# A change to a kernel

A Trainium2 kernel in raw Bass for eight cores. Each change is traced through the code before it is run; then its result is given, and at the end why.

## The inputs

From the reference program:

~~~python
kernel_name = 'mk_xattn_ffn_d4_seqx_r8_1b7636'
~~~

The reference program's inputs, by name, type and shape, before any split over the cores:

~~~text
x: float32 [8, 128, 128]
ctx_1024: float32 [8, 128, 128]
L0_xattn_in_proj_w: float32 [384, 128]
L0_xattn_in_proj_b: float32 [384]
L0_xattn_out_w: float32 [128, 128]
L0_xattn_out_b: float32 [128]
L0_ffn_ln_gamma: float32 [128]
L0_ffn_ln_beta: float32 [128]
L0_ffn_abel_w: float32 [128, 128]
L0_ffn_abel_b: float32 [128]
L0_ffn_moe_gate_w: float32 [128, 8]
L0_ffn_moe_gate_b: float32 [8]
L0_ffn_ew1: float32 [8, 128, 256]
L0_ffn_eb1: float32 [8, 256]
L0_ffn_ew2: float32 [8, 256, 128]
L0_ffn_eb2: float32 [8, 128]
L0_ffn_gens: float32 [3, 128, 128]
L0_ffn_gc_w: float32 [256, 1]
L0_ffn_gc_b: float32 [1]
L1_xattn_Wq: float32 [128, 128]
L1_xattn_bq: float32 [128]
L1_xattn_Wk: float32 [128, 128]
L1_xattn_bk: float32 [128]
L1_xattn_Wv: float32 [128, 128]
L1_xattn_bv: float32 [128]
L1_xattn_Wo: float32 [128, 128]
L1_xattn_bo: float32 [128]
L1_xattn_w1: float32 [64, 3]
L1_xattn_b1: float32 [64]
L1_xattn_w2: float32 [64, 64]
L1_xattn_b2: float32 [64]
L1_xattn_w3: float32 [1, 64]
L1_xattn_b3: float32 [1]
L1_ffn_w1: float32 [8, 512, 128]
L1_ffn_w2: float32 [8, 128, 256]
L1_ffn_router_w: float32 [8, 128]
L2_xattn_Wq: float32 [128, 128]
L2_xattn_Wk: float32 [128, 128]
L2_xattn_Wv: float32 [128, 128]
L2_xattn_Wo: float32 [128, 128]
L2_ffn_w_gate: float32 [512, 128]
L2_ffn_w_up: float32 [512, 128]
L2_ffn_w_down: float32 [128, 512]
L3_xattn_Wq: float32 [128, 512]
L3_xattn_Wkv: float32 [128, 1024]
L3_xattn_null_kv: float32 [2, 64]
L3_xattn_ln_q_g: float32 [512]
L3_xattn_ln_q_b: float32 [512]
L3_xattn_ln_out_g: float32 [512]
L3_xattn_ln_out_b: float32 [512]
L3_xattn_Wout: float32 [512, 128]
L3_ffn_gate_w: float32 [128, 8]
L3_ffn_gate_b: float32 [8]
L3_ffn_w1: float32 [8, 128, 512]
L3_ffn_b1: float32 [8, 512]
L3_ffn_w2: float32 [8, 512, 128]
L3_ffn_b2: float32 [8, 128]
~~~

## The kernel

This version passes the check below. Parts that the changes do not touch are left out, as marked.

~~~python
import concourse.bass as bass
from concourse import mybir
from contextlib import ExitStack
CORES = 8
T, D = 128, 128
NH, HD = 16, 8
GR, HG = 4, 4
E = 8
EPS = 1e-5
NEG = -1.0e30
LOG_T_MIN, LOG_T_MAX = -2.302585092994046, 2.302585092994046
LN2 = 0.6931471805599453
LOG_SCALE = -1.5 * LN2
MAGIC = 1.5 * 2.0 ** 23
LH, LD = 8, 64
INNER = LH * LD
BLOCKS = INNER // 128
SQUARINGS = 4
ROOT = 177.0 ** 0.5
X3 = 2.0 / 3.0
X1, X2 = X3 * (1 + ROOT) / 88, X3 * (1 + ROOT) / 352
X4, X5 = (-271 + 29 * ROOT) / (315 * X3), 11 * (-1 + ROOT) / (1260 * X3)
X6, X7 = 11 * (-9 + ROOT) / (5040 * X3), (89 - ROOT) / (5040 * X3 ** 2)
# ... lines 24 to 39 stand in the diff
def places(cols):
    at, out = 0, {}
    for name, width in cols.items():
        out[name] = (at, width)
        at += width
    return out, at
CONST_AT, CONST_N = places(CONST_COLS)
PARAM_AT, PARAM_N = places(PARAM_COLS)
ROW_AT, ROW_N = places(ROW_COLS)
def build(nc, x_in, ctx_in, gens_in, consts_in, params_in, rows_in, moe0_in, moe1_in, moe2_in, out):
    fp32, bf16, f32r, u32 = mybir.dt.float32, mybir.dt.bfloat16, mybir.dt.float32r, mybir.dt.uint32
    ALU, ACT, AX = mybir.AluOpType, mybir.ActivationFunctionType, mybir.AxisListType
    moe_in = [moe0_in, moe1_in, moe2_in]
    HG_SCALE = HD ** -0.5
    ctx = ExitStack()
    with ctx:
        def sb(name, shape, dt=fp32):
# ... lines 57 to 60 left out
        ctxT = sb("ctxT", [D, T])
# ... lines 62 to 75 left out
        gen, gen2, lift, mid, high, scaled, pw = [early[:, k].rearrange("p (a g n) -> p a g n", a=2, g=3) for k in range(7)]
# ... lines 77 to 81 left out
        def par(name, lo=0, n=None):
            at, width = PARAM_AT[name]
            return params[:, at + lo:at + (width if n is None else lo + n)]
# ... lines 85 to 104 left out
        V = sb("V", [T, 3, D])
# ... lines 106 to 185 left out
        bank = [ctx.enter_context(nc.psum_tensor(f"bank{i}", [128, 512], fp32)) for i in range(8)]
        xnT_at, q_at, oT_at, lg_at = slice(0, 128), slice(128, 256), slice(256, 384), slice(384, 384 + E)
        x_loaded, ctx_loaded, consts_loaded, masks_loaded, gens_loaded, rows_loaded, stored = [sem(n) for n in (
            "x_loaded", "ctx_loaded", "consts_loaded", "masks_loaded", "gens_loaded", "rows_loaded", "stored")]
        params_loaded = [sem(f"params_loaded{i}") for i in range(len(LOADS))]
# ... lines 191 to 194 left out
        x_ready, mv_ready, xn_ready, xnT_ps, xnT_ready = [sem(n) for n in (
            "x_ready", "mv_ready", "xn_ready", "xnT_ps", "xnT_ready")]
        kv_ps, k_ready, km_ready, v_ready = [sem(n) for n in ("kv_ps", "k_ready", "km_ready", "v_ready")]
        q_ps, q_ready, s_ps, max_ready, st_ps, exp_ready, av_done, oT_ready, out_ps = [
            sem(n) for n in ("q_ps", "q_ready", "s_ps", "max_ready", "st_ps", "exp_ready", "av_done",
                             "oT_ready", "out_ps")]
# ... lines 201 to 204 left out
        gen_ps, gen2_ready, lift_ready, mid_ready, pw_summed, pw_turned, pw_ready, sq_ps, sq_ready = [sem(n) for n in (
            "gen_ps", "gen2_ready", "lift_ready", "mid_ready", "pw_summed", "pw_turned", "pw_ready", "sq_ps", "sq_ready")]
# ... lines 207 to 238 left out
        TURN = {0: 1, 1: 2, 2: 3, 3: 4, 4: 5, 6: 6, 7: 7}
# ... lines 240 to 256 left out
        def _(sp):
            def load_params(n):
                first, last = LOADS[n]
                lo, hi = PARAM_AT[first][0], sum(PARAM_AT[last])
                sp.dma_start(params[:, lo:hi], params_in[:, lo:hi]).then_inc(params_loaded[n], 16)
            def load_output_weights(K):
                lo = PARAM_AT[f"l{K}_wo"][0]
                by_tile = params_in[:, lo:lo + D].rearrange("(r s d) n -> s r d n", r=GR, s=HG)
                for s in range(HG):
                    sp.dma_start(wo_by_tile[TILE * s:TILE * (s + 1), K], by_tile[s]).then_inc(wo_loaded[K], 16)
            def load_experts(m):
                for i in range(E // EXPERTS_PER_LOAD):
                    e = slice(EXPERTS_PER_LOAD * i, EXPERTS_PER_LOAD * (i + 1))
                    place, to = experts_of([moe0, moe1, moe2][m], m), e
                    if m == 2 and i >= E // EXPERTS_PER_LOAD // 2:
                        sp.wait_ge(down_ps, E)
                        place, to = experts_of(moe0, 2), slice(e.start - E // 2, e.stop - E // 2)
                    sp.dma_start(place[:, to, :], moe_in[m][:, e, :]).then_inc(moe_loaded[m][i], 16)
            sp.dma_start(x[:], x_in).then_inc(x_loaded, 16)
# ... lines 276 to 283 stand in the diff
            load_output_weights(0)
            load_params(2)
            load_params(3)
            load_experts(0)
            sp.dma_start(consts[:, masks:CONST_N], consts_in[:, masks:CONST_N]).then_inc(masks_loaded, 16)
            load_experts(1)
            load_output_weights(1)
            load_output_weights(2)
            load_params(4)
            load_params(5)
            load_experts(2)
            sp.wait_ge(x_ready, 8)
            sp.dma_start(out, x[:]).then_inc(stored, 16)
            sp.wait_ge(stored, 16)
        @block.gpsimd
        def _(pool):
            steps = [0]
            def link(ins):
# ... lines 302 to 321 left out
            def value_columns(K):
                pool.wait_ge(v_ready, K + 1)
                if K:
                    pool.wait_ge(av_done, K)
                nc.gpsimd.tensor_copy(head_columns[:, :, :, 0:HD], V[:, K].rearrange("p (r s d) -> p r s d", r=GR, s=HG)).then_inc(vz_ready, 1)
# ... lines 327 to 350 left out
            pool.wait_ge(gens_loaded, 16)
            idt3 = ident.unsqueeze(1).broadcast_to([128, 3, 128])
            link(nc.gpsimd.tensor_scalar(scaled[:, 0], gen[:, 0], X5 / X4 * SCALED, 0.0, ALU.mult, ALU.add))
            link(nc.gpsimd.tensor_tensor(high[:, 0], scaled[:, 0], idt3, ALU.add))
            nc.gpsimd.tensor_scalar(scaled[:, 1], gen[:, 0], SCALED, 0.0, ALU.mult, ALU.add)
# ... lines 356 to 363 left out
            pool.wait_ge(params_loaded[1], 16)
            nc.gpsimd.tensor_scalar(gammac[:], par("ln_gamma"), (1.0 + EPS) ** -0.5, None, ALU.mult).then_inc(gamma_made, 1)
# ... lines 366 to 380 left out
            pool.wait_ge(params_loaded[2], 16)
            for a, gain in enumerate((1.0 / (T * T), -1.0 / T, 1.0 / ((T - 1) * T))):
                nc.gpsimd.tensor_scalar(w1f[:, a], par("t_w1", 64 * a, 64), gain, None, ALU.mult).then_inc(w1_made, 1)
            nc.gpsimd.tensor_scalar(bqs[:], par("l1_bq"), HG_SCALE, None, ALU.mult).then_inc(w1_made, 1)
            deviation(2)
            pool.wait_ge(sq_ready, SQUARINGS + 2)
            nc.gpsimd.memset(Bd, 0.0).then_inc(bd_made, 1)
            pool.wait_ge(null_ready, 1)
            nc.gpsimd.tensor_tensor(nullpart, km[:, 3].unsqueeze(2).broadcast_to([128, BLOCKS, LD]),
                                    par("null_v").unsqueeze(1).broadcast_to([128, BLOCKS, LD]), ALU.mult).then_inc(null_made, 1)
# ... lines 391 to 393 left out
            linear_context()
            deviation(4)
            pool.wait_ge(params_loaded[5], 16)
            nc.gpsimd.tensor_tensor(gwo, par("l3_wo").rearrange("p (j d) -> p j d", j=BLOCKS),
                                    par("lno_g").unsqueeze(2).broadcast_to([128, BLOCKS, D]), ALU.mult).then_inc(gwo_made, 1)
            deviation(5)
            deviation3(0)
            deviation3(1)
            deviation(7)
        @block.scalar
        def _(act):
            copy = lambda dst, src: nc.scalar.activation(dst, src, ACT.Copy)
            def norm_turned(n):
                act.wait_ge(xnT_ps, TURN[n])
                src = bank[4][:, xnT_at]
                if n in (3, 7):
                    copy(rstd_row[:], src).then_inc(centred_ready, 1)
                else:
                    copy(xnT[:, n], src).then_inc(xnT_ready, 1)
            def keys_values(K, ps):
                act.wait_ge(kv_ps, K + 2)
                if K == 1:
                    act.wait_ge(params_loaded[2], 16)
                if K == 2:
                    copy(kT[:, K], bank[ps][:, 0:128]).then_inc(k_ready, 1)
                else:
                    nc.scalar.activation(kT[:, K], bank[ps][:, 0:128], ACT.Identity, bias=par(f"l{K}_bk"),
                                         accum_out=ksum[:]).then_inc(k_ready, 1)
                values_copied(K, ps)
            def values_copied(K, ps):
                copy(V[:, K], bank[ps][:, 128:256]).then_inc(v_ready, 1)
            def attention(K):
                if K != 1:
                    norm_turned(2 * K)
                src = bank[4][:, q_at]
                if K:
                    act.wait_ge(rstd_ps, RSTD_ROWS[2 * K])
                    copy(rstd_row[:], bank[RSTD_BANKS[2 * K]][:, 0:T]).then_inc(rstd_row_ready, 1)
                else:
                    act.wait_ge(q_ps, 1)
                if K == 1:
                    keys_values(2, 3)
                    act.wait_ge(q_scaled, 1)
                    act.wait_ge(w1_made, 4)
                    nc.scalar.activation(qT[:, 0], qscaled[:], ACT.Identity, bias=bqs[:],
                                         accum_out=qsum[:]).then_inc(q_ready, 1)
                    linear_keys()
                    for r in range(GR):
                        act.wait_ge(negF_ready, r + 1)
# ... lines 443 to 451 left out
                    for k in range(2):
                        act.wait_ge(mlp_ps, k + 1)
                        nc.scalar.activation(tmlp[:, k, :], bank[2][0:64, NH * k:NH * (k + 1)], ACT.Gelu,
                                             bias=par(f"t_b{k + 1}")[0:64]).then_inc(mlp_ready, 1)
                    act.preload_act_table(ACT.Exp)
                    act.wait_ge(logt_ready, 1)
                    act.wait_ge(ones_made, 2)
                    act.wait_ge(st_ps, 2 * GR)
                    nc.scalar.activation(tinv[:], logt[:], ACT.Exp, scale=-1.0, bias=log_gain[:]).then_inc(tinv_ready, 1)
                    act.wait_ge(tinv_ready, 1)
                    for h in range(HG):
                        nc.scalar.activation(Ex[:, T * h:T * (h + 1)], bank[ST_BANKS[1][0]][:, T * h:T * (h + 1)], ACT.Exp,
                                             scale=tinv[:, h:h + 1]).then_inc(head_exp_ready, 1)
                    for r in range(1, GR):
                        cols = slice(HG * T * r, HG * T * (r + 1))
                        act.wait_ge(ein_ready, r)
                        last = nc.scalar.activation(Ex[:, cols], Ein[:, cols], ACT.Exp)
                        last.then_inc(exp_ready, 2 if r == 1 else 1)
                    act.wait_ge(ctx_ps, 1)
                    for s in range(2):
                        rr = slice(64 * s, 64 * s + 64)
# ... lines 473 to 483 stand in the diff
                    for r in range(GR):
                        act.wait_ge(st_ps, GR * K + r + 1)
                        if K and r == 0:
                            act.wait_ge(av_done, K)
                        nc.scalar.activation(Ex[:, HG * T * r:HG * T * (r + 1)], bank[ST_BANKS[K][r]][:], ACT.Exp,
                                             scale=HG_SCALE).then_inc(exp_ready, 1)
                    if K == 0:
                        act.preload_act_table(ACT.Gelu)
            def squared_half(k, a):
                act.wait_ge(sq_ps, 2 * k + a + 1)
                return copy(pws[(k + 1) % 2][:, a], bank[6 + a][:, 0:384].rearrange("p (g n) -> p g n", g=3))
            def linear_keys():
                act.wait_ge(kmax_ready, 3)
                for j in range(BLOCKS):
                    nc.scalar.activation(EkT[:, j], bank[6][:, T * j:T * (j + 1)], ACT.Exp, bias=km[:, 1, j:j + 1],
                                         accum_out=km[:, 2, j:j + 1])
                nc.scalar.activation(km[:, 3], km[:, 0], ACT.Exp).then_inc(ekT_ready, 1)
            def experts(m):
                if m:
                    norm_turned([1, 3, 7][m])
                def router():
                    act.wait_ge(gap_ready, m + 1)
                    if m == 1:
                        nc.scalar.activation(pr[:], lg[:, 1], ACT.Exp, bias=sm[:, 1, 0:1],
                                             accum_out=sm[:, 1, 1:2]).then_inc(gap_done, 1)
                    else:
                        nc.scalar.activation(sm[:, m, 1:2], sm[:, m, 0:1], ACT.Tanh, scale=0.5).then_inc(gap_done, 1)
                if m == 0:
                    router()
                for e in range(E):
                    if m != 1 and e == 3:
                        act.wait_ge(wT_ps, 1 if m == 0 else 2)
                        if m == 0:
                            copy(late_wgt[:], bank[4][:, 0:2 * T])
                        copy(wT[:], bank[4][0:E, oT_at]).then_inc(wT_ready, 1)
                    src = up_at(m, e)
                    act.wait_ge(up_ps, E * m + e + 1)
                    if e >= RING:
                        act.wait_ge(down_ps, E * m + e - RING + 1)
                    if m == 1:
                        nc.scalar.activation(hg[:, e % RING], src[:, 0:256], ACT.Tanh, scale=0.5).then_inc(tanh_gate, 1)
                    else:
                        bias_at = sum(MOE_W[m][:2])
                        for c in range(CHUNKS[m]):
                            last = nc.scalar.activation(hs[:, e % RING, 128 * c:128 * (c + 1)], src[:, 128 * c:128 * (c + 1)],
                                                        ACT.Gelu, bias=expert(m, e)[:, bias_at + c:bias_at + c + 1])
                        last.then_inc(h_ready, 1)
                    if m == 0 and e == 0:
                        squared_half(0, 0)
                        squared_half(0, 1).then_inc(sq_ready, 1)
                        act.wait_ge(abel_ps, 1)
                        nc.scalar.activation(abel[:, 0], bank[5][:, 0:128], ACT.Gelu).then_inc(abel_ready, 1)
                    if m == 0 and e == 1:
                        squared_half(1, 0).then_inc(turn_ready, 1)
                    if m == 0 and e == 2:
                        squared_half(1, 1).then_inc(sq_ready, 1)
                    if m and e == 0:
                        router()
                    if m == 1 and 2 <= e < 5:
                        act.wait_ge(params_loaded[4], 16)
                        nc.scalar.activation(weights_scaled[e - 2], par(("l2_wg", "l2_wu", "l2_wd")[e - 2]), ACT.Abs,
                                             accum_out=wabs[:, e - 2:e - 1]).then_inc(wabs_ready, 1)
                if m == 1:
                    act.wait_ge(wsc_ready, 1)
                    act.wait_ge(ones_made, 3)
                    for k in range(3):
                        nc.scalar.activation(weights_scaled[k], par(("l2_wg", "l2_wu", "l2_wd")[k]), ACT.Identity, bias=magic[:],
                                             scale=wsc[:, 1, k:k + 1]).then_inc(wscaled, 1)
                if m == 0:
                    act.wait_ge(yT_ps, 1)
                    copy(yT[:], bank[4][:, xnT_at]).then_inc(yT_ready, 1)
# ... lines 555 to 563 left out
                act.preload_act_table(ACT.Exp)
                act.wait_ge(scale_ready, 1)
                nc.scalar.activation(hr[:, HALVES[1]], hh[:, HALVES[1]], ACT.Identity, bias=magic[:],
                                     scale=hsc[:, 2:3]).then_inc(hr_other, 1)
            def linear_attention():
                norm_turned(6)
                act.wait_ge(lno_ps, 1)
                copy(lno, bank[6][:, 0:256].rearrange("p (k n) -> p k n", k=2)).then_inc(lno_ready, 1)
                for i, c in enumerate(HALVES):
                    act.wait_ge(qs_ready, i + 1)
                    nc.scalar.activation(qe[:, c], qs[:, c], ACT.Exp).then_inc(qe_ready, 1)
                for i, c in enumerate(HALVES):
                    act.wait_ge(qeT_ps, i + 1)
                    copy(qeT.rearrange("p j t -> p (j t)")[:, c], bank[QET_BANKS[i]][:, c]).then_inc(qeT_ready, 1)
                for i, c in enumerate(HALVES):
                    act.wait_ge(o3T_ps, i + 1)
                    copy(o3T.rearrange("p j t -> p (j t)")[:, c], bank[O3T_BANKS[i]][:, c]).then_inc(o3T_ready, 1)
                act.preload_act_table(ACT.Gelu)
            act.preload_act_table(ACT.Exp)
            attention(0)
            keys_values(1, 2)
            act.wait_ge(pw_turned, 1)
            copy(pw[:, 1], bank[7][:, 0:384].rearrange("p (g n) -> p g n", g=3)).then_inc(pw_ready, 1)
            experts(0)
            act.wait_ge(v3_ps, 1)
            copy(V3, bank[7][:]).then_inc(v3_ready, 1)
            attention(1)
            experts(1)
            attention(2)
            bit_ffn()
            linear_attention()
            experts(2)
        @block.vector
        def _(dve):
            steps = [0]
            def link(ins):
                steps[0] += 1
                ins.then_inc(dchain, 1)
                dve.wait_ge(dchain, steps[0])
            def signal(ins):
                steps[0] += 1
                ins.then_inc(dchain, 1)
                return steps[0]
            mask = mask4[:].unsqueeze(2).broadcast_to([128, HG, T])
            def layer_norm(n):
                src = out_of(n // 2) if n in (1, 3, 5) else x[:]
                link(nc.vector.bn_stats(bn[:], src))
                link(nc.vector.bn_aggr(mv[:, n], bn[:]))
                if n == 6:
                    nc.vector.tensor_scalar(xn[:, n], x[:], mv[:, n, 0:1], None, ALU.subtract).then_inc(xn_ready, 1)
                    link(nc.vector.tensor_scalar(ve3[:, 2:3], mv[:, n, 1:2], EPS, EPS, ALU.add, ALU.mult))
                    return
                if n == 5:
                    nc.vector.tensor_scalar(xn[:, n], src, mv[:, n, 0:1], None, ALU.subtract).then_inc(xn_ready, 1)
                    nc.vector.tensor_scalar(veps[:, n:n + 1], mv[:, n, 1:2], EPS, None, ALU.add).then_inc(veps_ready, 1)
                    return
                shift = EPS ** 2 / (1.0 + EPS) if n == 1 else EPS
                nc.vector.tensor_scalar(veps[:, n:n + 1], mv[:, n, 1:2], shift, None, ALU.add).then_inc(veps_ready, 1)
                if n == 1:
                    nc.vector.tensor_scalar(veps[:, 8:9], mv[:, 1, 1:2], EPS, None, ALU.add).then_inc(mv_ready, 1)
                    residual(0)
                    series_sum()
                if n in (2, 3, 4, 7):
                    nc.vector.tensor_scalar(xn[:, n], src, mv[:, n, 0:1], None, ALU.subtract).then_inc(xn_ready, 1)
                    if n == 3:
                        residual(1)
                    if n in (3, 7):
                        dve.wait_ge(rstd_ps, RSTD_ROWS[n])
                        dve.wait_ge(centred_ready, 1 if n == 3 else 2)
                        nc.vector.tensor_tensor(xnT[:, n], rstd_row[:], bank[RSTD_BANKS[n]][:, 0:T],
                                                ALU.mult).then_inc(xnT_ready, 1)
                    return
                dve.wait_ge(rstd_ready, n + 1 if n < 6 else n)
                nc.vector.tensor_scalar(xn[:, n], src, mv[:, n, 0:1], rstd[:, n:n + 1], ALU.subtract,
                                        ALU.mult).then_inc(xn_ready, 1)
            def series_fourth():
                dve.wait_ge(gens_loaded, 16)
                dve.wait_ge(gen2_ready, 2)
                nc.vector.scalar_tensor_tensor(flat(lift), flat(gen), X1 / (X2 * SCALED), flat(gen2), ALU.mult,
                                               ALU.add).then_inc(lift_ready, 1)
            def series_eighth():
                dve.wait_ge(gen_ps, 3)
# ... lines 646 to 650 left out
            def series_sum():
                dve.wait_ge(gen_ps, 4)
                dve.wait_ge(low_summed, 1)
                nc.vector.scalar_tensor_tensor(pw[:, 0], bank[6][:, 0:384].rearrange("p (g n) -> p g n", g=3), X4 * FOURTH,
                                               pw[:, 0], ALU.mult, ALU.add).then_inc(pw_summed, 1)
            def squared(k, a=0):
# ... lines 657 to 667 left out
                last.then_inc(sq_ready, 1)
            def rotation_step(k):
                dve.wait_ge(sq_ps, 2 * SQUARINGS + k)
                nc.vector.tensor_copy([rot23, rot][k][:, 0:D], bank[6][:, 0:128]).then_inc(sq_ready, 1)
                if k == 1:
                    dve.wait_ge(sq_ready, SQUARINGS + 2)
                    nc.vector.scalar_tensor_tensor(gjunk[:, 1], rot[:, 0:D], 1.0, par("gc_m"), ALU.mult, ALU.mult,
                                                   accum_out=rot[:, D:D + 1]).then_inc(sq_ready, 1)
            def attention(K):
# ... lines 677 to 681 left out
                if K:
                    if K == 1:
                        dve.wait_ge(xnT_ps, TURN[2])
                        nc.vector.tensor_copy(xnT[:, 2], bank[4][:, xnT_at]).then_inc(xnT_ready, 1)
# ... lines 686 to 721 left out
            def masked_keys():
                dve.wait_ge(params_loaded[0], 16)
                dve.wait_ge(kv_ps, 1)
                for masked in (Kmr, Km):
                    nc.vector.scalar_tensor_tensor(masked[:].rearrange("p (s t) -> p s t", s=HG),
                                                   bank[3][:, 0:128].unsqueeze(1).broadcast_to([D, HG, T]), par("l0_bk"), mask,
# ... lines 728 to 771 left out
            def linear_key_maxima():
                dve.wait_ge(kT3_ps, 1)
                dve.wait_ge(params_loaded[3], 16)
                nc.vector.tensor_reduce(km[:, 0], bank[6][:].rearrange("p (j t) -> p j t", j=BLOCKS), AX.X,
                                        ALU.max).then_inc(kmax_ready, 1)
            def linear_key_shift():
                dve.wait_ge(kmax_ready, 1)
                link(nc.vector.tensor_tensor(km[:, 0], km[:, 0], par("null_k"), ALU.max))
                nc.vector.tensor_scalar(km[:, 1], km[:, 0], -1.0, None, ALU.mult).then_inc(kmax_ready, 1)
                dve.wait_ge(kmax_ready, 2)
                nc.vector.tensor_tensor(km[:, 0], par("null_k"), km[:, 1], ALU.add).then_inc(kmax_ready, 1)
# ... lines 783 to 787 left out
            def experts(m):
                layer_norm([1, 3, 7][m])
                if m == 0:
                    dve.wait_ge(xnT_ps, TURN[1])
                    dve.wait_ge(gamma_made, 1)
                    nc.vector.tensor_scalar(xnT[:, 1], bank[4][:, xnT_at], gammac[:], par("ln_beta"), ALU.mult,
                                            ALU.add).then_inc(xnT_ready, 1)
# ... lines 795 to 804 left out
                if m == 0:
                    dve.wait_ge(abel_ready, 1)
                    link(nc.vector.scalar_tensor_tensor(gjunk[:, 0], abel[:, 0], 1.0, par("gc_a"), ALU.mult, ALU.mult,
                                                        accum_out=gz[:, 0:1]))
                    nc.vector.tensor_scalar(gz[:, 1:2], gz[:, 0:1], par("gc_b"), 0.5, ALU.add, ALU.mult).then_inc(gz_ready, 1)
# ... lines 810 to 871 left out
            def gate_scores(m):
# ... lines 873 to 878 left out
                else:
                    link(nc.vector.tensor_tensor(lg[:, m], src, par("l0_gate_b" if m == 0 else "l3_gate_b"), ALU.add))
# ... lines 881 to 972 left out
            def linear_attention():
                layer_norm(6)
                dve.wait_ge(params_loaded[5], 16)
# ... lines 976 to 982 left out
                for i, c in enumerate(HALVES):
                    last = nc.vector.scalar_tensor_tensor(qg[:, 0, c], bank[i][:, c], mv3[:, 0, 0:1], par("lnq_g")[:, c],
# ... lines 985 to 987 left out
                normed = [signal(nc.vector.scalar_tensor_tensor(qg[:, 1, c], qg[:, 0, c], rs3[:, 0:1], par("lnq_b")[:, c], ALU.mult,
# ... lines 989 to 1021 left out
            dve.wait_ge(params_loaded[1], 16)
# ... lines 1023 to 1030 left out
        def _(pe):
            mm = nc.tensor.matmul
            def keys_values(K, ps):
                wk, wv = par(f"l{K}_wk"), par(f"l{K}_wv")
                mm(bank[ps][:, 0:128], wk, ctxT[:], start=True, stop=True)
                mm(bank[ps][:, 128:256], ctxT[:], wv, start=True, stop=True).then_inc(kv_ps, 1)
            def turn_norm(n):
                pe.wait_ge(xn_ready, n + 1)
                nc.tensor.transpose(bank[4][:, xnT_at], xn[:, n], ident).then_inc(xnT_ps, 1)
            def scale_row(n):
                pe.wait_ge(rstd_ready, n + 1 if n < 6 else n)
                mm(bank[RSTD_BANKS[n]][:, 0:T], rstd[:, n:n + 1].broadcast_to([T, D]), ident, start=True,
                   stop=True).then_inc(rstd_ps, 1)
            def attention(K):
                g = GR * K
                turn_norm(2 * K)
                if K == 0:
                    keep_clock(EARLY_FILL)
                    pe.wait_ge(ctx_loaded, 16)
                    pe.wait_ge(params_loaded[0], 16)
                    mm(bank[3][:, 0:128], par("l0_wk"), ctxT[:], start=True, stop=True).then_inc(kv_ps, 1)
                else:
# ... lines 1053 to 1064 stand in the diff
                    causal_turned(2)
                def scores(r):
                    rr = slice(32 * r, 32 * r + 32)
                    dst = bank[S_BANKS[K][r]]
                    left, right = (qT[:, 0], Km) if K == 1 else (qTr, Kmr)
                    mm(dst[:], left[rr], right[rr], start=K < 2, stop=True).then_inc(s_ps, 1)
                def scores_turned(*groups):
                    for s in range(HG):
                        cols = slice(T * s, T * (s + 1))
                        for r in groups:
                            rr = slice(32 * r, 32 * r + 32)
                            mm(bank[ST_BANKS[K][r]][:, cols], Km[rr, cols], qT[rr, K // 2], start=K < 2 and s == 0,
                               stop=True, skip_group_check=True)
                def less_maxima(r):
                    if K == 1:
                        pe.wait_ge(negF_ready, r + 1)
                    else:
# ... lines 1082 to 1108 left out
                if K == 1:
# ... lines 1110 to 1129 left out
                    mm(hidden, w1f[:, 1], negF[:], start=False, stop=False)
                    pe.wait_ge(feat_ready, 2)
                    mm(hidden, w1f[:, 2], F[:, 2], start=False, stop=True).then_inc(mlp_ps, 1)
                    pe.wait_ge(mlp_ready, 1)
                    mm(bank[2][0:64, NH:2 * NH], par("t_w2")[0:64], tmlp[:, 0], start=True, stop=True).then_inc(mlp_ps, 1)
                    mm(bank[3][:, 0:NH], ones[0:1], par("t_b3")[0:1].broadcast_to([1, NH]), start=True, stop=False)
                    pe.wait_ge(mlp_ready, 2)
                    mm(bank[3][:, 0:NH], par("t_w3")[0:64], tmlp[:, 1], start=False, stop=True).then_inc(mlp_ps, 1)
                    pe.wait_ge(ek_ready, 1)
                    pe.wait_ge(v3_ready, 1)
                    for j in range(BLOCKS):
                        cols = slice(128 * j, 128 * (j + 1))
                        last = mm(bank[6][:, cols], Ek[:, cols], V3[:, cols], start=True, stop=True)
                    last.then_inc(ctx_ps, 1)
                    for r in range(GR):
                        values(r)
                elif K == 0:
# ... lines 1147 to 1154 stand in the diff
                    pe.wait_ge(gen2_ready, 1)
                    for k in range(3):
                        last = nc.tensor.transpose(bank[7][:, 128 * k:128 * (k + 1)], gen2[:, 0, k, :], ident)
                    last.then_inc(gen_ps, 1)
                    less_maxima(0)
                    less_maxima(1)
                    scores_turned(2, 3)
                    less_maxima(2)
                    less_maxima(3)
                    for r in range(GR):
                        values(r)
                    pe.wait_ge(lift_ready, 1)
                    product(gen2, lift, 6).then_inc(gen_ps, 1)
                else:
                    pe.wait_ge(q_ready, 4)
                    pe.wait_ge(km_ready, 5)
                    for r in range(GR):
                        scores(r)
                    pe.wait_ge(q_ready, 5)
                    causal_turned(3)
                    scores_turned(*range(GR))
# ... lines 1176 to 1183 left out
                if K < 2:
                    pe.wait_ge(rows_loaded, 16)
                    pe.wait_ge(params_loaded[1], 16)
                    mm(out_of(K), par(f"l{K}_bv").broadcast_to([D, T]), par(f"l{K}_wo"), start=True, stop=False)
# ... lines 1188 to 1200 left out
            def keep_clock(n, ps=7):
                for _ in range(n):
                    mm(bank[ps][:, 0:128], ones[:], ones[:], start=True, stop=True)
            def linear_keys():
                pe.wait_ge(params_loaded[3], 16)
                for j in range(BLOCKS):
                    last = mm(bank[6][:, T * j:T * (j + 1)], par("l3_wk", 128 * j, 128), ctxT[:], start=True, stop=True)
                last.then_inc(kT3_ps, 1)
            def linear_values():
                pe.wait_ge(params_loaded[3], 16)
                mm(bank[7][:], ctxT[:], par("l3_wv"), start=True, stop=True).then_inc(v3_ps, 1)
            def product_half(left, right, ps, a):
                for k in range(3):
                    last = mm(bank[ps + a][:, 128 * k:128 * k + 128], left[:, 1 - a, k, :], right[:, a, k, :], start=True,
                              stop=True)
                return last
            def product(left, right, ps):
                product_half(left, right, ps, 0)
                return product_half(left, right, ps, 1)
            def squaring(k, halves=(0,)):
                power = pws[k % 2]
                if k:
                    pe.wait_ge(sq_ready, k)
                else:
                    pe.wait_ge(pw_ready, 1)
                if k < SQUARINGS - 1:
                    for a in halves:
                        product_half(power, power, 6, a).then_inc(sq_ps, 1)
                else:
                    for a, i in ((1, 0), (1, 1), (0, 2)):
                        last = mm(bank[6 + a][:, 128 * i:128 * i + 128], power[:, 1 - a, i, :], power[:, a, i, :], start=True,
                                  stop=True)
                    last.then_inc(sq_ps, 1)
            def turned(k):
                pe.wait_ge(turn_ready, k)
                for i in range(3):
                    last = nc.tensor.transpose(bank[7][:, 128 * i:128 * (i + 1)], pws[(k + 1) % 2][:, 0, i, :], ident)
                last.then_inc(sq_ps, 1)
            def rotation_step(k):
                pe.wait_ge(sq_ready, SQUARINGS + k)
                mm(bank[6][:, 0:128], pw[:, 1, 1 - k, :], pw[:, 0, 2, :] if k == 0 else rot23[:], start=True,
                   stop=True).then_inc(sq_ps, 1)
            def experts(m):
                n = [1, 3, 7][m]
                if m == 0:
                    pe.wait_ge(pw_summed, 1)
                    for i in range(3):
                        last = nc.tensor.transpose(bank[7][:, 128 * i:128 * (i + 1)], pw[:, 0, i, :], ident)
                    last.then_inc(pw_turned, 1)
                turn_norm(n)
                if m:
                    if m == 1:
                        pe.wait_ge(ctx_copied, 2)
                    scale_row(n)
                    keep_clock(1)
                pe.wait_ge(xnT_ready, TURN[n])
                w1 = MOE_W[m][0]
                def router():
                    mm(bank[4][:, lg_at], xnT[:, n], par(["l0_gate", "l1_gate", "l3_gate"][m]), start=True,
                       stop=True).then_inc(lg_ps, 1)
                if m == 0:
                    router()
                def abelian():
                    mm(bank[5][:, 0:128], ones[0:1, 0:T], row("abel_b"), start=True, stop=False)
                    mm(bank[5][:, 0:128], xnT[:, n], par("abel_w"), start=False, stop=True).then_inc(abel_ps, 1)
                def up(e):
                    ring = len(UP_RING[m])
                    if e % EXPERTS_PER_LOAD == 0:
                        pe.wait_ge(moe_loaded[m][e // EXPERTS_PER_LOAD], 16)
                    if e >= ring:
                        pe.wait_ge(h_ready, E * m + e - ring + 1)
                    for c in range(w1 // 128):
                        cols = slice(128 * c, 128 * (c + 1))
                        last = mm(up_at(m, e)[:, cols], expert(m, e)[:, cols], xnT[:, n], start=True, stop=True)
                    last.then_inc(up_ps, 1)
                def down(e):
                    if m == 0 and e == E - 1:
                        pe.wait_ge(sq_ready, SQUARINGS)
                    else:
                        ring = 2 if m == 0 else len(DOWN_BANKS[m])
                        if e >= ring:
# ... lines 1282 to 1293 left out
                        for i in range(2):
                            mm(bank[4][:, T * i:T * (i + 1)], wgt[:, 0, LATE + i:LATE + i + 1].broadcast_to([T, D]), ident,
                               start=True, stop=True)
                    nc.tensor.transpose(bank[4][0:E, oT_at], wgt[:, m], ident).then_inc(wT_ps, 1)
                def second_biases():
                    pe.wait_ge(wT_ready, 1 if m == 0 else 2)
                    mm(bank[5][:, 0:D], wT[:], par("l0_b2" if m == 0 else "l3_b2")[0:E], start=True, stop=True).then_inc(bias_ps, 1)
                lag = LAG[m]
                for t in range(E + lag):
                    if t < E:
                        up(t)
                    if m and t == 0:
                        router()
                    if m != 1 and t == (2 if m == 0 else 3):
                        router_turned()
                    if m != 1 and t == 4:
                        second_biases()
                    if t >= lag:
                        down(t - lag)
                    if m == 0 and t == 0:
                        squaring(0, (0, 1))
                        abelian()
                    elif m == 0 and t < 2 * SQUARINGS - 2:
                        squaring((t + 1) // 2) if t % 2 else turned(t // 2)
                    elif m == 0 and t < 2 * SQUARINGS:
                        rotation_step(t - (2 * SQUARINGS - 2))
                    if m == 1 and t == 6:
                        pe.wait_ge(wabs_ready, 3)
                        mm(bank[4][:, 0:3], ones[:], wabs[:], start=True, stop=True).then_inc(wtot_ps, 1)
                if m == 0:
                    pe.wait_ge(y_ready, 1)
                    nc.tensor.transpose(bank[4][:, xnT_at], acc[:, (LATE - 1) % 2], ident).then_inc(yT_ps, 1)
                    pe.wait_ge(sq_ready, SQUARINGS + 3)
                    for i in range(2):
                        pe.wait_ge(late_ready, i + 1)
                        mm(bank[5][:, 128:129 + D], late_yT[:, i], rot[:], start=i == 0, stop=False)
                    pe.wait_ge(yT_ready, 1)
                    mm(bank[5][:, 128:129 + D], yT[:], rot[:], start=False, stop=True).then_inc(r_ps, 1)
            def bit_ffn():
                pe.wait_ge(xq_ready, 1)
                nc.tensor.transpose(bank[4][:].bitcast(bf16)[:, 0:T], xq[:], identb[:]).then_inc(xqT_ps, 1)
# ... lines 1335 to 1352 left out
            def linear_attention():
                turn_norm(6)
                keep_clock(2)
                pe.wait_ge(params_loaded[5], 16)
                pe.wait_ge(xnT_ready, TURN[6])
                for i, c in enumerate(HALVES):
                    mm(bank[i][:, c], xnT[:, 6], par("l3_wq")[:, c], start=True, stop=True).then_inc(q3_ps, 1)
                pe.wait_ge(gwo_made, 1)
                for j in range(BLOCKS):
                    mm(bank[6][:, 0:128], par("lno_b", j, 1).broadcast_to([128, T]), par("l3_wo", 128 * j, 128),
# ... lines 1363 to 1396 left out
            pe.wait_ge(params_loaded[2], 16)
            keys_values(1, 2)
# ... lines 1399 to 1401 left out
            keys_values(2, 3)
# ... lines 1403 to 1420 left out
def kernel(**inputs):
# ... lines 1422 to 1441 left out
    p["l0_bq"], p["l0_bk"], p["l0_bv"] = col(b[0:D]), col(b[D:2 * D]), col(b[2 * D:])
# ... lines 1443 to 1445 left out
    p["gc_a"], p["gc_m"], p["gc_b"] = wide(g["L0_ffn_gc_w"][:D]), wide(g["L0_ffn_gc_w"][D:]), wide(g["L0_ffn_gc_b"])
# ... lines 1447 to 1454 left out
    p["l1_gate"] = g["L1_ffn_router_w"].T
    p["l2_wg"], p["l2_wu"], p["l2_wd"] = g["L2_ffn_w_gate"].T, g["L2_ffn_w_up"].T, chunks(g["L2_ffn_w_down"].T)
    p["l3_wq"], p["l3_wk"], p["l3_wv"] = g["L3_xattn_Wq"], g["L3_xattn_Wkv"][:, :INNER], g["L3_xattn_Wkv"][:, INNER:]
    p["l3_wo"] = chunks(g["L3_xattn_Wout"])
    nk, nv = g["L3_xattn_null_kv"][0], g["L3_xattn_null_kv"][1]
    p["null_k"], p["null_v"] = col(np.concatenate([nk] * LH)), wide(nv)
# ... lines 1461 to 1463 left out
    p["l0_b2"], p["l3_b2"] = pad(g["L0_ffn_eb2"]), pad(g["L3_ffn_b2"])
# ... lines 1465 to 1482 left out
    shared = dict(
        gens_in=np.stack([gens, gens.transpose(0, 2, 1)]).transpose(2, 0, 1, 3),
# ... lines 1485 to 1497 left out
~~~

## The check

Each version is built for the chip and then run in the instruction-level simulator with its race detector on. The run must end, and the outputs must be finite and agree with the reference within bounds. A version can fail by a data race, a semaphore race, a deadlock, NaN or inf, wrong values, a read of memory that it has not written, or a refusal by the build. The simulator fills memory that was never written with NaN and refuses most reads of bytes that still belong to an earlier tile. The race detector takes semaphore waits and drains, with what follows from them, as order. Queue order serves between TensorE's matmuls and transposes, except in the row-tile case below; on another engine it does not order a compute instruction's write after an earlier compute instruction's read, whatever the distance. It also counts as data races, when nothing orders them, two engines on one PSUM bank and 32-partition quadrant, reads included; two matmuls from different row tiles of one tiling mode into one bank and quadrant; and two Pool instructions in which different Q7 cores both read or both write the same 16 partitions, the cores being counted from each operand's start partition. A wait on an engine's compute instruction covers its earlier compute instructions. Most reads of SBUF or PSUM bytes last written under another tensor's name are refused, padding included.

## Change 1, to the kernel above

~~~diff
--- before.py
+++ after.py
@@ -24,16 +24,16 @@
 Y2 = (857 - 58 * ROOT) / 630
 CONST_COLS = dict(iota8=8, ind16=16, causal_q=128, causal_k=128)
 PARAM_COLS = dict(
-    l0_wq=128, l0_wk=128, l0_bq=1, l0_bk=1, l0_wv=128,
+    l0_wk=128, l0_bk=1, l0_wq=128, l0_bq=1, l0_wv=128,
     l0_bv=1, l0_wo=128, ln_gamma=1, ln_beta=1, abel_w=128, l0_gate=8, l0_gate_b=8, l0_b2=128, gc_a=128, gc_m=128, gc_b=1,
     l1_wq=128, l1_wk=128, l1_wv=128, l1_wo=128, l1_bq=1, l1_bk=1, l1_bv=1,
     t_w1=192, t_b1=1, t_w2=64, t_b2=1, t_w3=128, t_b3=1, l1_gate=8,
     l2_wq=128, l2_wk=128, l2_wv=128, l2_wo=128, l3_wk=512, l3_wv=512, null_k=4, null_v=64,
     l2_wg=512, l2_wu=512, l2_wd=512,
     l3_wq=512, l3_wo=512, lnq_g=512, lnq_b=512, lno_g=4, lno_b=4, l3_gate=8, l3_gate_b=8, l3_b2=128)
-LOADS = [("l0_wq", "l0_bk"), ("l0_bv", "gc_b"), ("l1_wq", "l1_gate"), ("l2_wq", "null_v"), ("l2_wg", "l2_wd"),
-         ("l3_wq", "l3_b2"), ("l0_wv", "l0_wv")]
-FIRST_VALUES = 6
+LOADS = [("l0_wk", "l0_bk"), ("l0_bv", "gc_b"), ("l1_wq", "l1_gate"), ("l2_wq", "null_v"), ("l2_wg", "l2_wd"),
+         ("l3_wq", "l3_b2"), ("l0_wv", "l0_wv"), ("l0_wq", "l0_bq")]
+FIRST_VALUES, FIRST_QUERIES = 6, 7
 ROW_COLS = dict(l0_bo=128, l1_bo=128, abel_b=128)
 MOE_W = [(256, 256, 2), (512, 256, 0), (512, 512, 4)]
 EXPERTS_PER_LOAD = 2
@@ -276,8 +276,9 @@
             masks = CONST_AT["causal_q"][0]
             sp.dma_start(ctxT[:], ctx_in).then_inc(ctx_loaded, 16)
             load_params(0)
+            load_params(FIRST_QUERIES)
+            sp.dma_start(gen, gens_in).then_inc(gens_loaded, 16)
             load_params(FIRST_VALUES)
-            sp.dma_start(gen, gens_in).then_inc(gens_loaded, 16)
             sp.dma_start(rows[:], rows_in).then_inc(rows_loaded, 16)
             load_params(1)
             sp.dma_start(consts[:, 0:masks], consts_in[:, 0:masks]).then_inc(consts_loaded, 16)
@@ -473,11 +474,11 @@
                         copy(Bs[rr], bank[6][rr].rearrange("p (j e) -> p j e", j=BLOCKS)[:, :, rr]).then_inc(ctx_copied, 1)
                 else:
                     if K == 0:
-                        act.wait_ge(params_loaded[0], 16)
+                        act.wait_ge(params_loaded[FIRST_QUERIES], 16)
                         nc.scalar.activation(qTr[:], src, ACT.Identity, bias=par("l0_bq")).then_inc(q_ready, 1)
                         nc.scalar.activation(qT[:, 0], src, ACT.Identity, bias=par("l0_bq")).then_inc(q_ready, 1)
                         act.wait_ge(kv_ps, 2)
-                        copy(V[:, 0], bank[6][:, 0:128]).then_inc(v_ready, 1)
+                        copy(V[:, 0], bank[2][:, 384:512]).then_inc(v_ready, 1)
                         for a in range(2):
                             act.wait_ge(gen_ps, a + 1)
                             copy(gen2[:, a], bank[6 + a][:, 0:384].rearrange("p (g n) -> p g n", g=3)).then_inc(gen2_ready, 1)
@@ -1053,12 +1054,12 @@
                     keep_clock(1, 5)
                     scale_row(2 * K)
                 pe.wait_ge(xnT_ready, TURN[2 * K])
+                if K == 0:
+                    pe.wait_ge(params_loaded[FIRST_QUERIES], 16)
                 mm(bank[4][:, q_at], par(f"l{K}_wq"), xnT[:, 2 * K], start=True, stop=True).then_inc(q_ps, 1)
                 if K == 1:
                     keep_clock(4, 5)
                 if K == 0:
-                    pe.wait_ge(params_loaded[FIRST_VALUES], 16)
-                    mm(bank[6][:, 0:128], ctxT[:], par("l0_wv"), start=True, stop=True).then_inc(kv_ps, 1)
                     keep_clock(LATER_FILL)
                 if K == 2:
                     pe.wait_ge(rstd_row_ready, 2)
@@ -1147,8 +1148,9 @@
                     for r in range(GR):
                         scores(r)
                     pe.wait_ge(gens_loaded, 16)
-                    pe.wait_ge(v_ready, 1)
                     product_half(gen, gen, 6, 0).then_inc(gen_ps, 1)
+                    pe.wait_ge(params_loaded[FIRST_VALUES], 16)
+                    mm(bank[2][:, 384:512], ctxT[:], par("l0_wv"), start=True, stop=True).then_inc(kv_ps, 1)
                     pe.wait_ge(q_ready, 2)
                     pe.wait_ge(km_ready, 2)
                     scores_turned(0, 1)
~~~

### Trace

1. The diff, hunk by hunk.
- PARAM_COLS puts `l0_wk, l0_bk` before `l0_wq, l0_bq`. LOADS[0] becomes wk/bk (129 columns), and LOADS[7] is new with wq/bq (129 columns). `params_loaded` grows to eight semaphores.
- SP: load 7 follows load 0, and gens now goes before load 6 (wv).
- ACT: the `l0_bq` wait moves to `params_loaded[7]`. V0 is copied from `bank[2][:, 384:512]` instead of `bank[6][:, 0:128]`.
- PE, before the queries: a wait on load 7 is added. The V0 matmul with its load 6 wait leaves this place.
- PE, K == 0 branch: `pe.wait_ge(v_ready, 1)` is removed. After the generator product, a load 6 wait and the V0 matmul into bank 2, columns 384 to 511, are added.

2. Is every parameter column still loaded? The first columns are wk 0-127, bk 128, wq 129-256, bq 257, wv 258-385. `load_params` runs from `PARAM_AT[first][0]` to `sum(PARAM_AT[last])`, so load 0 covers 0:129, load 7 covers 129:258, and load 6 covers 258:386. Load 1 starts at `l0_bv`, 386. There is no gap and no overlap.

3. Does each reader wait on the right load?
- PE reads `l0_wk` after `params_loaded[0]`.
- DVE `masked_keys` reads `l0_bk` after `params_loaded[0]`.
- PE reads `l0_wq` after the new wait on load 7, and ACT reads `l0_bq` after load 7.
- PE reads `l0_wv` after load 6.
Each semaphore has one DMA and a wait of 16, so the full increment is required.

4. Semaphore counts. `kv_ps` goes to 1 with the key matmul and to 2 with the V0 matmul, both on PE in order. `keys_values(1, 2)` waits for 3, as before. `gen_ps` 1 now comes before `kv_ps` 2. ACT waits for `kv_ps` 2 and then `gen_ps` 1, and both arrive without PE needing anything from ACT beyond `q_ready`. PE next needs `q_ready` 2, which ACT raises before its `kv_ps` 2 wait. No cycle shows.

5. Bank 6. V0 used to live there, and `v_ready` 1 guarded the product in bank 6 against the ACT copy. V0 no longer touches bank 6, so `product_half(gen, gen, 6, 0)` does not need that wait for V0. Removing it is sound for bank 6.

6. Bank 2. Is it free from the V0 matmul until ACT has copied V0? PE order in this branch is: scores(0..3), the generator product into bank 6, the V0 matmul into bank 2, waits on `q_ready` 2 and `km_ready` 2, `scores_turned(0, 1)`, wait on `gen2_ready` 1, three transposes into bank 7, `less_maxima(0)` and (1), `scores_turned(2, 3)`. The table lines for `S_BANKS` and `ST_BANKS` are left out, so the placement has to follow from the constraints on the printed lines.

7. Four score banks. `mm(dst[:], ...)` fills all 512 columns of a bank for each r, with no wait between the four. The r slices are `32 * r`, hence different row tiles, which may not share a bank and quadrant. So scores need four distinct banks.

8. Two more banks. `scores_turned(0, 1)` writes all four 128-column blocks of `ST_BANKS[0][0]` and `[0][1]`. Besides the two DMA waits, only `q_ready` 2 and `km_ready` 2 stand in front, and none of them says that the score maxima were read. These two banks must therefore be distinct from the score banks: six banks are full at once.

9. Which banks cannot serve?
- Bank 6 receives the generator product between the scores and the turned scores, and ACT reads it before `gen2_ready` 1. It can be neither a score bank nor ST 0/1.
- Bank 7 receives the gen2 transposes right after `scores_turned(0, 1)`, with only `gen2_ready` 1 in front. As an ST 0/1 bank its scores would be overwritten. As a score bank it would meet the DVE maxima with nothing printed to order it.
The remaining banks are 0 to 5, exactly six. Bank 4 fits as a turned bank, since ACT's reads of q end at `q_ready` 2. Bank 3 fits too, since DVE's key reads have to end by `km_ready` 2. So bank 2 belongs either to the scores or to ST 0/1.

10. Case one: bank 2 is a score bank. Scores(r) writes it and raises `s_ps`, and DVE then reduces it for the maxima. PE goes on at once to the product and, after load 6, writes columns 384 to 511 of the same bank. The waits in between are `gens_loaded` and `params_loaded[6]`, both DMA semaphores. Nothing orders that write after the DVE maxima read. The bytes of the fourth head overlap, and even disjoint columns would collide, because the Trainium skill's PSUM page makes two engines on one bank and quadrant a collision. The data would also be wrong, as the head's scores become values.

11. Case two: bank 2 is ST 0 or 1. After the V0 matmul, `scores_turned(0, 1)` writes the bank behind `q_ready` 2 and `km_ready` 2. ACT's `copy(V[:, 0], bank[2][:, 384:512])` comes after both `q_ready` increments, so `q_ready` 2 does not cover it. The `v_ready` wait is removed, and none stands between the V0 matmul and `scores_turned(0, 1)`. PE write against ACT read, again unordered.

12. Could bank 2 be only ST 2 or 3? Then `gen2_ready` 1, which ACT raises after the V0 copy, would order that copy before `scores_turned(2, 3)`, and the change would be sound. The count in steps 7 to 9 leaves only five banks for six simultaneous uses in that arrangement. The late position of `scores_turned(2, 3)` behind `less_maxima(0)` and (1) also fits reuse of score banks. This escape remains only through unseen waits.

13. The remaining V0 path. Pool's `value_columns(0)` waits for `v_ready` 1, which still follows the copy. The later `keys_values(1, 2)` writes bank 2 in PE order after `less_maxima` and values, past `gen2_ready` 1, so the V0 copy is done by then.

14. Weighing. Parameter splits, counts and bank 6 hold. The new tenant of bank 2 shares it with live attention scores, and no printed wait separates the engines. The access race would be met before any comparison of outputs. The forecast is a data race on PSUM bank 2.

Verdict before the run: it fails with a data race (chance of passing: 13 in 100).

### Result

The version failed with a data race.

~~~text
PsumBankConflict: PSUM bank conflict (core 0): DVE READ(bank2) and the earlier PE WRITE(bank2) both use PSUM bank 2, partitions 0-31, and nothing orders them: the earlier instruction is PE instruction #25 and engine DVE is only synchronized with PE instructions through #20.
Prior Instruction I-999 :  PE Matmult wait:S[params_loaded6]>=16 out=[dt.float32@bank2_set+384:[[512, 128], [1, 128]]] in=[dt.float32@params_set+258:[[7296, 128], [1, 128]], dt.float32@ctxT_set:[[128, 128], [1, 128]]] start_tensor_calc=True stop_tensor_calc=True tile_size=(128, 128) tile_position=(0, 0)  update:S[kv_ps]++1
Current Instruction I-481 : DVE TensorReduce wait:S[s_ps]>=3 out=[dt.bfloat16@negmb_set+8:[[32, 128], [1, 4]]] in=[dt.float32@bank2_set:[[512, 128], [128, 4], [1, 128]]] op=AluOpType.max axis=AxisListType.X negate=True  update:S[max_ready]++1
~~~

## Trying a fix

Step 10 found it: bank 2 is a score bank. PE's V0 matmul, #25 with `kv_ps`++1, meets DVE's maximum behind `s_ps` >= 3; DVE is synchronized only through PE #20. V0 needs a bank without scores: columns 384 to 511 of bank 6, beside the generator product, suffice.

~~~diff
--- before.py
+++ after.py
@@ -479,5 +479,5 @@
                         nc.scalar.activation(qT[:, 0], src, ACT.Identity, bias=par("l0_bq")).then_inc(q_ready, 1)
                         act.wait_ge(kv_ps, 2)
-                        copy(V[:, 0], bank[2][:, 384:512]).then_inc(v_ready, 1)
+                        copy(V[:, 0], bank[6][:, 384:512]).then_inc(v_ready, 1)
                         for a in range(2):
                             act.wait_ge(gen_ps, a + 1)
@@ -1151,5 +1151,5 @@
                     product_half(gen, gen, 6, 0).then_inc(gen_ps, 1)
                     pe.wait_ge(params_loaded[FIRST_VALUES], 16)
-                    mm(bank[2][:, 384:512], ctxT[:], par("l0_wv"), start=True, stop=True).then_inc(kv_ps, 1)
+                    mm(bank[6][:, 384:512], ctxT[:], par("l0_wv"), start=True, stop=True).then_inc(kv_ps, 1)
                     pe.wait_ge(q_ready, 2)
                     pe.wait_ge(km_ready, 2)
~~~

The product fills columns 0 to 383 of bank 6 and is complete, so the V0 start flag harms no open sum. ACT waits for `kv_ps` 2 before it reads either part, hence after both PE writes. The next printed product in bank 6 waits for `lift_ready`, which follows `gen2_ready` 2 and so both copies. What remains is a second fault in unseen lines, perhaps one that the removed `v_ready` wait used to cover. Chance of passing: 90 in 100.

The patched version passed the check.

The run confirms that bank 6 can hold V0 beside the generator product, and that the removed `v_ready` wait hid no second fault; the patched version was not run on a chip. The patch cures the fault and adds no wait. It gives up only the place in bank 2; the split loads, their order and the later V0 matmul remain. That bank 6 carries no scores rests on step 9's inference about left-out tables.

## Why change 1 failed

The deciding rule is in the check and on the Trainium skill's PSUM page: two engines on one bank and quadrant need order between them. Before the change V0 lay in bank 6, away from the scores, with `pe.wait_ge(v_ready, 1)` before the generator product. A chip would likely be harmed (not run): that page reports status 1004 and wrong reads for such collisions, and even without one, DVE takes its maximum over values instead of that head's scores if the V0 write lands first.

The trace in hindsight. The forecast was right. Step 10 decided it, and it holds. Steps 7 to 9 and 12 deduced bank 2's role without the left-out tables, and step 9 assumed by elimination that banks 0 to 5 hold the six live uses. The message shows bank 2 to be a score bank, which settles the choice between steps 10 and 11: case one holds, case two does not occur. Its `params_set+258` agrees with the layout in step 2. Step 4 says that PE needs nothing from ACT beyond `q_ready`, which is false: the query matmul also waits for `xnT_ready`, which ACT raises in `norm_turned(0)`. ACT does so before its `kv_ps` 2 wait, so still no cycle follows. The `v_ready` wait in step 11 was not the fault reported, and the patched version passes without it: once V0 lies in bank 6, ACT's copy is ordered before the next printed write there by `gen2_ready` and `lift_ready`.

To carry over. When a matmul is moved to another PSUM bank or later on PE, list who last filled that bank in the same quadrants and which other engine still reads or writes there, and find the wait, direct or through other waits, that orders that access against the new write; a wait on the operand's DMA does not cover it where, as here, nothing waited for that access before the DMA was started.
